# A change to a kernel

A Trainium2 kernel in raw Bass. Each change is traced through the code before it is run; then its result is given, and at the end why.

## The inputs

From the reference program:

~~~python
kernel_name = 'mk_perceiver_d2_seqx_r4_8350c2'
~~~

The reference program's inputs, by name, type and shape:

~~~text
x: float32 [32, 32, 256]
ctx_1024: float32 [32, 257, 256]
itok_BxS_8_8191: int32 [32, 32]
itok_BxS2_1_8191: int32 [32, 257]
mask_BxSxS2_if1: int32 [32, 32, 257]
L0_xattn_W_q: float32 [256, 256]
L0_xattn_W_k: float32 [256, 256]
L0_xattn_W_v: float32 [256, 256]
L0_xattn_W_o: float32 [256, 256]
L0_attn_w_qkv: float32 [256, 768]
L0_attn_b_qkv: float32 [768]
L0_attn_w_out: float32 [256, 256]
L0_attn_b_out: float32 [256]
L0_ffn_w_gate: float32 [768, 256]
L0_ffn_w_up: float32 [768, 256]
L0_ffn_w_down: float32 [256, 768]
L1_xattn_edge_index: int32 [2, 16]
L1_xattn_Wq: float32 [256, 256]
L1_xattn_bq: float32 [256]
L1_xattn_Wk: float32 [256, 256]
L1_xattn_bk: float32 [256]
L1_xattn_Wv: float32 [256, 256]
L1_xattn_bv: float32 [256]
L1_attn_lt_w_in: float32 [768, 256]
L1_attn_lt_b_in: float32 [768]
L1_attn_lt_w_out: float32 [256, 256]
L1_attn_lt_b_out: float32 [256]
L1_attn_st_w_in: float32 [768, 256]
L1_attn_st_b_in: float32 [768]
L1_attn_st_w_out: float32 [256, 256]
L1_attn_st_b_out: float32 [256]
L1_attn_protos: float32 [8, 256]
L1_attn_fus_w: float32 [256, 512]
L1_attn_fus_b: float32 [256]
L1_ffn_router_weight: float32 [256, 8]
L1_ffn_w1: float32 [8, 256, 704]
L1_ffn_w2: float32 [8, 352, 256]
~~~

## The kernel

This version passes the check below. Parts that the changes do not touch are left out, as marked.

~~~python
from contextlib import ExitStack
import math
import numpy as np
import concourse.bass as bass
from concourse import mybir
F32 = mybir.dt.float32
I32 = mybir.dt.int32
I16 = mybir.dt.int16
BF16 = mybir.dt.bfloat16
ALU = mybir.AluOpType
ACT = mybir.ActivationFunctionType
AX = mybir.AxisListType
NB, SQ, D, SK = 32, 32, 256, 257
NH, DH = 16, 16
P = 128
NT = NB * SQ // P
BT = P // SQ
KT = D // P
NG = NH // 4
FF = 768
FT = FF // P
QB = 32
NE, FE = 8, 352
FCH = [(0, 128), (128, 128), (256, 96)]
T_ALL = NT * P
MB = (2 * T_ALL - NE) // P + NE
XR = D + NE
ROUND = 1.5 * 2.0 ** 23
BIG = 3e38
FAR = 2.0 ** 16
LN_EPS = 1e-5
# ... lines 32 to 43 left out
def at_least(eng, sem, value):
    if isinstance(value, int) and value <= 0:
        return
    eng.wait_ge(sem, value)
# ... lines 48 to 53 left out
        self.start, self.per, self.first = self.base + self.n, per, first
# ... lines 55 to 64 left out
    def link(self, eng, ins):
        eng.wait_ge(self.sem, self.done(ins))
class Uses:
    def __init__(self, order):
        self.index, self.first = {}, {}
# ... lines 70 to 76 left out
    def __init__(self, tensor, at=0):
        self.tensor, self.at = tensor, at
# ... lines 79 to 83 left out
        piece = self.tensor[0:shape[0], self.at:self.at + held]
# ... lines 85 to 91 left out
def build(nc, a, out):
    with ExitStack() as ctx:
        def sb(name, shape, dt=F32, where=ctx):
            return where.enter_context(nc.sbuf_tensor(name, shape, dt))
        def sem(name):
            return ctx.enter_context(nc.semaphore(name))
        psum = ctx.enter_context(nc.psum_tensor("psum", [P, 8, 512], F32))
        bank = [psum[:, i, :] for i in range(8)]
# ... lines 100 to 144 left out
        ratio, cx, segment, tiles, first_own, second_own = [], [], [], [], [], []
# ... lines 146 to 161 left out
        self.last = cst[0:16, C_LAST:C_LAST + 16]
        self.half = cst[:, C_HALF:C_HALF + 16]
# ... lines 164 to 182 left out
        self.below = cst[:, E_BELOW:E_BELOW + P]
# ... lines 184 to 202 left out
def distance_attention(nc, block, a, sb_, own_sems, given_back, gone, sem, ratio_sem, psum, bank, c, cst, x, w, loaded, x_loaded, wn, late, early):
    with ExitStack() as own:
        def sb(name, shape, dt=F32):
            return sb_(name, shape, dt, own)
        PER = NBLK // (BT * (NT - 2))
        N = NT * BT
        round_by = sb("round_by", [P, 1])
# ... lines 210 to 218 left out
        bias = [sb(f"bias{i}", [P, NG, SK]) for i in range(2)]
# ... lines 220 to 222 left out
        prob = [sb(f"prob{i}", [P, NG, SK]) for i in range(2)]
        mx, negm = sb("mx", [P, BT, NG]), sb("negm", [P, BT, NG])
        esum, rden = [sb(f"esum{i}", [P, BT, NG]) for i in range(2)], sb("rden", [P, BT, NG])
        pT = [sb(f"pT{i}", [P, NG, 2, P]) for i in range(2)]
# ... lines 227 to 230 left out
        oT, xn, xT = sb("oT", [P, KT, P]), sb("xn", [P, D]), sb("xT", [P, KT, P])
        stat, mv, rstd = sb("stat", [P, 6]), sb("mv", [P, 2]), sb("rstd", [P, 1])
        veps = sb("veps", [P, 1])
# ... lines 234 to 239 left out
        st = Steps(sem("xa_dve_steps"))
# ... lines 241 to 246 left out
        negm_ready, p_ready = sem("negm_ready"), sem("p_ready")
        pt_full, pt_done = sem("pt_full"), [sem("pt0_done"), sem("pt1_done")]
        pv_done, keys_read = sem("pv_done"), sem("keys_read")
        var_ready, rstd_ready, xn_ready = sem("var_ready"), sem("rstd_ready"), sem("xn_ready")
# ... lines 251 to 264 left out
        ratio = RatioAttention(nc, lambda name, shape: (late if name[0:-1] in IN_LATE else early).take(shape),
                               lambda name: ratio_sem("ra_" + name), psum, bank, c, x, w, loaded)
# ... lines 267 to 293 left out
        def _(act):
# ... lines 295 to 310 left out
            def exps(n, g):
# ... lines 312 to 319 left out
                nc.scalar.activation(prob[n % 2][:, g, :], s_sb[n % 2][:, g, :], ACT.Exp,
                                     bias=negm[:, b, g:g + 1], accum_out=esum[t % 2][:, b, g:g + 1]) \
# ... lines 322 to 514 left out
        def _(dve):
# ... lines 516 to 519 left out
            def norm(t):
                dve.wait_ge(rstd_ready, t + 1)
                at_least(dve, misc_full, uses["xT", t - 1] if t > 0 else 0)
                nc.vector.tensor_scalar(xn[:], x[:, t, :], mv[:, 0:1], rstd[:], ALU.subtract, ALU.mult) \
                    .then_inc(xn_ready, 1)
# ... lines 525 to 552 left out
            def copy_turned(n):
# ... lines 554 to 558 left out
                dve.wait_ge(p_ready, 4 * n + 4)
# ... lines 560 to 564 left out
            def denominators(t):
                dve.wait_ge(p_ready, 4 * BT * (t + 1))
# ... lines 567 to 572 left out
            def own_heads_of(t):
# ... lines 574 to 576 left out
                src = oo[:].rearrange("p (n h q) -> p n h q", n=BT * KT, h=2)
# ... lines 578 to 656 left out
        def _(pool):
            nc.gpsimd.memset(round_by[:], ROUND).then_inc(round_set, 1)
            pool.wait_ge(round_set, 1)
            pool.wait_ge(cst_loaded, 16)
            def root(t):
                pool.wait_ge(var_ready, t + 1)
                nc.gpsimd.tensor_tensor(rstd[:], veps[:], c.half[:, 0:1], ALU.pow).then_inc(rstd_ready, 1)
# ... lines 664 to 708 left out
        ins = nc.tensor.transpose(dst[:, P * k:P * k + P], src[:, P * k:P * k + P], c.ident)
# ... lines 710 to 719 left out
        ins = nc.tensor.matmul(dst[:, 0:D], lhs_T[:, k, :], weight[:, k, :], start=(k == 0), stop=(k == n - 1))
    return ins
def spread_heads(eng, kbd, kT, head):
    src = kT[:].rearrange("p (b k) -> p b k", b=BT)
# ... lines 724 to 756 left out
def turn_blocks(nc, pT, prob):
    return nc.vector.transpose(pT[:].rearrange("p n q -> p (n q)"), prob[:].rearrange("p n k -> p (n k)"))
# ... lines 759 to 762 left out
        own, at = slice(SQ * h, SQ * h + SQ), DH * (h % 2)
        ins = nc.vector.tensor_tensor(
            o[own, :].rearrange("p (b i d) -> p i b d", b=BT, i=NG),
            shares(src)[own, :, :, at:at + DH],
            rden[own, :].rearrange("p (i b) -> p i b", b=BT).unsqueeze(3).broadcast_to([SQ, NG, BT, DH]), ALU.mult)
# ... lines 768 to 785 left out
class RatioAttention:
    def __init__(self, nc, sb, sem, psum, bank, c, x, w, loaded):
        xn, xT = [sb(f"xn{i}", [P, D]) for i in range(2)], [sb(f"xT{i}", [P, KT, P]) for i in range(3)]
        stat, mv = sb("stat", [P, 6]), [sb(f"mv{i}", [P, 2]) for i in range(2)]
        veps, rstd = [sb(f"veps{i}", [P, 1]) for i in range(2)], [sb(f"rstd{i}", [P, 1]) for i in range(2)]
# ... lines 791 to 795 left out
        square, inverse, num, prob, pT = ([sb(f"{name}{i}", [P, NH, SQ]) for i in range(2)]
# ... lines 797 to 799 left out
        s_banks, x_bank, qk_bank, v_bank, o_banks, y_bank = psum[:, 0:2, :], *bank[4:7], psum[:, 2:4, :], bank[7]
        eps, below = sb("eps", [P, 1]), [sb(f"below{i}", [P, 1]) for i in range(2)]
        st = Steps(sem("dve_steps"))
        below_ready = sem("below_ready")
        each_token = sb("each_token", [P, P])
        consts_set, marked, row_full, row_ready = sem("consts_set"), sem("marked"), sem("row_full"), sem("row_ready")
        var_ready, rstd_ready, xn_ready = sem("var_ready"), sem("rstd_ready"), sem("xn_ready")
# ... lines 807 to 811 left out
        sub_ready, p_ready, pT_ready = sem("sub_ready"), sem("p_ready"), sem("pT_ready")
        o_full, o_read, o_ready, oT_ready = sem("o_full"), sem("o_read"), sem("o_ready"), sem("oT_ready")
        y_full, y_done = sem("y_full"), sem("y_done")
# ... lines 815 to 817 left out
        def root(pool, n):
            pool.wait_ge(var_ready, n + 1)
            nc.gpsimd.tensor_tensor(rstd[n % 2][:], veps[n % 2][:], c.half[:, 0:1], ALU.pow).then_inc(rstd_ready, 1)
        def shift(pool, n):
            pool.wait_ge(rstd_ready, n + 1)
            nc.gpsimd.tensor_scalar(below[n % 2][:], mv[n % 2][:, 0:1], rstd[n % 2][:], -1.0, ALU.mult, ALU.mult) \
                .then_inc(below_ready, 1)
# ... lines 825 to 829 left out
        def pool_step(pool, u):
# ... lines 831 to 833 left out
            if there(u):
                pool.wait_ge(v_done, u + 1)
                at_least(pool, o_full, u - 1)
# ... lines 837 to 844 left out
            if there(u + 1):
                n = u + 1
                pool.wait_ge(s_read, n + 1)
                at_least(pool, p_ready, n - 1)
                for i, half in enumerate(HALVES):
                    pool.wait_ge(inverse_ready, 2 * n + i + 1)
                    nc.gpsimd.tensor_tensor(num[n % 2][:, half, :], square[n % 2][:, half, :],
                                            inverse[n % 2][:, half, :], ALU.mult).then_inc(ratio_ready, 1)
                    pool.wait_ge(ratio_ready, 2 * n + i + 1)
                    nc.gpsimd.tensor_tensor(num[n % 2][:, half, :], num[n % 2][:, half, :],
                                            c.causal.unsqueeze(1).broadcast_to([P, NH // 2, SQ]), ALU.add) \
                        .then_inc(masked_ready, 1)
        def act_own(act, n):
            act.wait_ge(o_full, n + 1)
            at_least(act, o_ready, n)
            nc.scalar.copy(sums[:].rearrange("p (i b) -> p i b", b=BT), shares(o_banks)[:, :, :, 32])
            for h in range(4):
                mine, at = slice(SQ * h, SQ * h + SQ), DH * (h % 2)
# ... lines 863 to 865 left out
        def act_norm(act, n):
            act.wait_ge(below_ready, n - 1)
            act.wait_ge(xn_ready, n)
            at_least(act, xT_full, n - 1)
            nc.scalar.activation(xn[n % 2][:], x[:, n, :], ACT.Identity, bias=below[n % 2][:], scale=rstd[n % 2][:]) \
                .then_inc(xn_ready, 1)
        def act_output(act, n):
            act.wait_ge(y_full, n + 1)
            nc.scalar.copy(x[:, n, :], y_bank[:, 0:D]).then_inc(y_done, 1)
        def act_exp(act, u):
            act.wait_ge(sub_ready, u + 1)
            at_least(act, pT_ready, u - 1)
            nc.scalar.activation(prob[u % 2][:], num[u % 2][:], ACT.Exp).then_inc(p_ready, 1)
        def act_step(act, u):
# ... lines 880 to 890 left out
            if there(u + 2):
# ... lines 892 to 894 left out
                for m in range(KT):
                    at = P * (KT + m)
                    ins = nc.scalar.activation(kT[:, m, :], qk_bank[:, at:at + P], ACT.Identity,
                                               bias=w["ra_bqk"][:, KT + m:KT + m + 1])
                ins.then_inc(k_ready, 1)
                at_least(act, s_full, n - 1)
                for m in range(KT):
                    at = P * m
                    nc.scalar.activation(q2T[n % 2][:, m, :], qk_bank[:, at:at + P], ACT.Square,
                                         bias=w["ra_bqk"][:, m:m + 1])
                    ins = nc.scalar.activation(qm2T[n % 2][:, m, :], qk_bank[:, at:at + P], ACT.Identity,
                                               bias=bq2[:, m:m + 1], scale=-2.0)
# ... lines 907 to 909 left out
            if there(u + 1):
# ... lines 911 to 913 left out
                nc.scalar.activation(in_banks(inverse[n % 2]), s_banks[:, :, D:2 * D], ACT.Identity, bias=eps[:]) \
                    .then_inc(den_ready, 1)
                nc.scalar.activation(in_banks(square[n % 2]), s_banks[:, :, 0:D], ACT.Square, scale=0.5) \
# ... lines 917 to 923 left out
                act_output(act, u - 1)
        def pe_start(pe):
            pe.wait_ge(loaded["ratio"], 16 * len(GROUPS["ratio"]))
            pe.wait_ge(consts_set, 1)
            for k in range(KT):
# ... lines 929 to 939 stand in the diff
                                       stop=(k == KT - 1), skip_group_check=True)
            ins.then_inc(y_full, 1)
        def pe_values(pe, u):
            pe.wait_ge(pT_ready, u + 1)
            pe.wait_ge(vbd_ready, u + 1)
            at_least(pe, o_read, u)
            weigh_values(nc, o_banks, pT[u % 2], vbd[u % 2], c).then_inc(o_full, 1)
        def pe_step(pe, u):
            if there(u + 3):
                n = u + 3
                pe.wait_ge(xn_ready, n + 1)
                at_least(pe, xT_done, n)
                turn_tokens(nc, x_bank, xn[n % 2], c).then_inc(xT_full, 1)
# ... lines 953 to 970 left out
            if there(u - 1):
                pe_output(pe, u - 1)
            if there(u):
                pe_values(pe, u)
        def norm_stats(dve, n):
            i = n % 2
            st.link(dve, nc.vector.bn_stats(stat[:], x[:, n, :]))
            at_least(dve, xn_ready, n - 1)
            st.link(dve, nc.vector.bn_aggr(mv[i][:], stat[:]))
            nc.vector.tensor_scalar(veps[i][:], mv[i][:, 1:2], LN_EPS, None, ALU.add).then_inc(var_ready, 1)
        def norm_apply(dve, n):
            i = n % 2
            dve.wait_ge(rstd_ready, n + 1)
            at_least(dve, xT_full, n - 1)
            nc.vector.tensor_scalar(xn[i][:], x[:, n, :], mv[i][:, 0:1], rstd[i][:], ALU.subtract, ALU.mult) \
                .then_inc(xn_ready, 1)
        def features(dve, n):
            dve.wait_ge(o_read, n + 1)
            st.link(dve, nc.vector.reciprocal(rden[:], sums[:]))
            nc.vector.tensor_tensor(
# ... lines 991 to 993 left out
                ALU.mult).then_inc(o_ready, 1)
            dve.wait_ge(o_ready, n + 1)
            at_least(dve, y_full, n - 1)
            to_features(nc, oT[n % 2], o).then_inc(oT_ready, 1)
        def off_maximum(dve, n):
            here = num[n % 2]
            for i, half in enumerate(HALVES):
                dve.wait_ge(masked_ready, 2 * n + i + 1)
                ins = nc.vector.tensor_reduce(mx[:, half], here[:, half, :], AX.X, ALU.max)
# ... lines 1003 to 1008 stand in the diff
            st.done(nc.vector.memset(each_token[:], 1.0))
            st.done(nc.vector.tensor_copy(wide[:], w["ra_bv"][:].broadcast_to([P, KT, P])))
            st.link(dve, nc.vector.tensor_scalar(bq2[:], w["ra_bqk"][:, 0:KT], -2.0, None, ALU.mult))
            dve.sem_inc(consts_set, 1)
        def dve_row(dve):
            dve.wait_ge(row_full, 1)
            nc.vector.tensor_tensor(row[:], qk_bank[:, 0:D], w["ra_bo"][:], ALU.add).then_inc(row_ready, 1)
        def dve_step(dve, u):
            if there(u - 1):
                features(dve, u - 1)
            if there(u):
                off_maximum(dve, u)
# ... lines 1021 to 1029 stand in the diff
                for half in HALVES:
                    nc.vector.reciprocal(inverse[n % 2][:, half, :], inverse[n % 2][:, half, :]) \
                        .then_inc(inverse_ready, 1)
        self.root, self.norm_stats, self.norm_apply = root, norm_stats, norm_apply
        self.pool_start, self.pe_start, self.dve_start, self.dve_row = pool_start, pe_start, dve_start, dve_row
# ... lines 1035 to 1057 stand in the diff
    unit, raw, squashed = sb("unit", [P, 1]), sb("raw", [P, 1]), sb("squashed", [P, 1])
# ... lines 1059 to 1064 stand in the diff
    act_steps = Steps(fsem("act_steps"))
    wt_full, wt_done = fsem("wt_full"), fsem("wt_done")
    veps_ready, rstd_ready = fsem("veps_ready"), fsem("rstd_ready")
    top_ready, top_turned = fsem("top_ready"), fsem("top_turned")
# ... lines 1069 to 1078 stand in the diff
    context = ContextAttention(nc, a, lambda name, shape: (wn_left if wn_left.has(shape) else shared).take(shape),
                               lambda name: sem("cx_" + name), bank, c, x, w, loaded, cx, Region(used_up))
    DOWN = [bank[7], bank[6]]
    def integers(piece):
        return piece.bitcast(I16).rearrange("p (n two) -> p n two", two=2)[:, :, 0]
    def piece_of(n):
        n %= 2 * FT
        return n // 2, n % 2
    def turned(copy, n):
        src = RING[n % len(RING)].rearrange("p (j o) -> p j o", j=4)
        if n < 6:
            dst = (w_gate_T, w_up_T)[n // 3]
            return copy(dst[:].rearrange("p k (o q) -> p (k o) q", q=P)[:, 4 * (n % 3):4 * (n % 3) + 4, :], src)
        i = n - 6
        return copy(w_down_T[:].rearrange("p f (o q) -> p (f o) q", q=P)[:, 4 * i:4 * i + 4, :], src)
    @block.sync
    def _(sp):
        sp.wait_ge(given_back, 1)
        sp.wait_ge(ratio.o_full, NT)
# ... lines 1098 to 1102 left out
            sp.dma_start(cx.rows[t][:], a["ctx_tiles"][t]).then_inc(cx.rows_loaded[t], 16)
        sp.wait_ge(wt_full, 9)
        context.rows_load(sp)
        sp.wait_ge(top_ready, O + 1)
        context.tiles_load(sp)
    @block.gpsimd
# ... lines 1109 to 1114 stand in the diff
            nc.gpsimd.tensor_tensor(rstd[:, at], veps[:, at], c.half[:, at], ALU.pow).then_inc(rstd_ready, 1)
        context.pool_start(pool)
        for u in range(-4, NT - 3):
            context.pool(pool, u)
        segment.pool_start(pool)
# ... lines 1120 to 1122 left out
    def _(act):
        def to_integers(piece, i):
            return nc.scalar.activation(piece, piece, ACT.Identity, bias=round_by[:], scale=inv[:, i:i + 1])
        def evict(n):
            act.wait_ge(gu_full, n + 1)
            m, h = piece_of(n)
            dst = (gate, up)[n // (2 * FT)]
            nc.scalar.copy(dst[:, m, 512 * h:512 * h + 512], bank[2 + n % 6][:]).then_inc(gu_done, 1)
        def turned_weights(first, count):
            for n in range(first, first + count):
                act.wait_ge(wt_full, n + 1)
                turned(nc.scalar.copy, n).then_inc(wt_done, 1)
        act.wait_ge(given_back, 1)
        ratio.act_own(act, NT - 2)
        turned_weights(0, 6)
        ratio.act_exp(act, NT - 1)
# ... lines 1139 to 1148 stand in the diff
            src = bank[i % 2][:].rearrange("p (j k t) -> p j k t", j=2, k=KT)
            for j in range(2):
                at = P * (2 * i + j)
                ins = nc.scalar.copy(xT[:, :, at:at + P], src[:, j, :, :])
            ins.then_inc(xT_done, 1)
        nc.scalar.activation(squashed[:], scale[:, X:X + 1], ACT.Sigmoid)
# ... lines 1155 to 1179 stand in the diff
                to_integers(gate[:, m, T // 4 * q:T // 4 * (q + 1)], O).then_inc(o_1, 1)
        for u in range(-3, NT + 1):
            context.act(act, u)
            if u >= NT - 2:
                segment.act(act, u - NT - 1)
    @block.tensor
    def _(pe):
# ... lines 1187 to 1193 left out
        def turn_weights(first, count):
            for n in range(first, first + count):
                at_least(pe, wt_done, n - len(RING) + 1)
                for j in range(4):
                    if n < 6:
                        i = 4 * (n % 3) + j
                        src = wgu[:, n // 3, :].rearrange("p (o k q) -> p k o q", o=FT, k=KT)[:, i // FT, i % FT, :]
                    else:
                        i = 4 * (n - 6) + j
                        src = wgu[:, 2, :].rearrange("p (o f q) -> p f o q", o=KT, f=FT)[:, i // KT, i % KT, :]
                    ins = nc.tensor.transpose(RING[n % len(RING)][:, P * j:P * j + P], src, c.ident)
                ins.then_inc(wt_full, 1)
        pe.wait_ge(given_back, 1)
        for done in (ratio.xT_done, ratio.qk_done, ratio.v_done, ratio.s_read):
            pe.wait_ge(done, NT)
# ... lines 1209 to 1218 stand in the diff
            at_least(pe, xT_done, i - 1)
            for j in range(2):
                ins = turn_tokens(nc, bank[i % 2][:, D * j:D * j + D], xn[:, 2 * i + j, :], c)
            ins.then_inc(xT_full, 1)
        for n in range(4 * FT):
# ... lines 1224 to 1232 left out
            if n == 2 * FT:
                spread_top(G)
        spread_top(U)
        spread_top(H)
# ... lines 1237 to 1241 left out
        spread_top(O)
# ... lines 1243 to 1247 left out
        for t in range(NT):
            at_least(pe, added, t - 1)
            for f in range(FT):
                if t % (NT // 4) == 0:
                    pe.wait_ge(o_ready, FT * (4 * t // NT) + f + 1)
                ins = nc.tensor.matmul(DOWN[t % 2][:, 0:D], gate[:, f, P * t:P * t + P], w_down_T[:, f, :],
                                       start=(f == 0), stop=(f == FT - 1))
            ins.then_inc(y_full, 1)
# ... lines 1256 to 1265 left out
        pe.wait_ge(context.y_done, NT)
    @block.vector
    def _(dve):
        def magnitude(i, n, piece):
            return nc.vector.tensor_reduce(peak[:, i, n:n + 1], piece, AX.XY if len(piece.shape) == 3 else AX.X,
                                           ALU.max, apply_absolute_value=True)
        def top_of(i, n):
            nc.vector.tensor_reduce(top[:, i:i + 1], peak[:, i, 0:n], AX.X, ALU.max).then_inc(top_ready, 1)
        def most_of(i):
            dve.wait_ge(top_turned, i + 1)
            nc.vector.tensor_reduce(most[0:1, i:i + 1], turned_top, AX.X, ALU.max).then_inc(most_ready, 1)
        def set_scale(i, by):
            dve.wait_ge(topall_full, i + 1)
            st.link(dve, nc.vector.tensor_scalar(scale[:, i:i + 1], topall, by, 1e-12, ALU.mult, ALU.max))
        def scales(i, unit_of=None):
            if unit_of is None:
                set_scale(i, 1.0 / 32767.0)
                nc.vector.reciprocal(inv[:, i:i + 1], scale[:, i:i + 1]).then_inc(scale_set[i], 1)
            else:
                set_scale(i, share[:, i:i + 1])
                st.link(dve, nc.vector.reciprocal(raw[:], scale[:, i:i + 1]))
                nc.vector.tensor_tensor(inv[:, i:i + 1], raw[:], unit_of, ALU.mult).then_inc(scale_set[i], 1)
        def stats_of(first, last):
            for t in range(first, last):
                ins = nc.vector.bn_stats(stats[:, t, :], x[:, t, :])
            st.link(dve, ins)
        def variance(i, first, last):
# ... lines 1293 to 1328 stand in the diff
            dve.wait_ge(gu_done, n + 1)
            m, h = piece_of(n)
            ins = magnitude(G, n, gate[:, m, 512 * h:512 * h + 512])
        st.link(dve, ins)
        top_of(G, 2 * FT)
# ... lines 1334 to 1355 stand in the diff
                st.link(dve, largest_up(FT - 1))
                top_of(U, FT)
        st.link(dve, ins)
        top_of(H, FT)
# ... lines 1360 to 1373 stand in the diff
        most_of(O)
        scales(O, unit[:])
        context.dve_consts(dve)
        segment.dve_row(dve)
        def rounded(q):
            for m in range(FT):
                dve.wait_ge(o_1, FT * q + m + 1)
                piece = gate[:, m, T // 4 * q:T // 4 * (q + 1)]
                nc.vector.tensor_scalar(piece, piece, ROUND, scale[:, O:O + 1], ALU.subtract, ALU.mult) \
                    .then_inc(o_ready, 1)
        def add(t):
            dve.wait_ge(y_full, t + 1)
# ... lines 1386 to 1407 left out
        for u in range(1, NT + 1):
# ... lines 1409 to 1412 left out
            if u in (3, 4):
                dve.wait_ge(context.y_done, u - 2)
# ... lines 1415 to 1420 left out
class ContextAttention:
    def __init__(self, nc, a, sb, sem, bank, c, x, w, loaded, cx, far_from):
        SCALE = D ** -0.5
        xn, xT = [sb(f"xn{i}", [P, D]) for i in range(2)], [sb(f"xT{i}", [P, KT, P]) for i in range(2)]
        stat, mv = sb("stat", [P, 6]), [sb(f"mv{i}", [P, 2]) for i in range(2)]
        veps, rstd = [sb(f"veps{i}", [P, 1]) for i in range(2)], [sb(f"rstd{i}", [P, 1]) for i in range(2)]
        far = [far_from.take([P, BT, KT, SK]) for i in range(2)], [far_from.take([P, BT, 2, D]) for i in range(2)]
        ctxT, rows = cx.turned + far[0], cx.rows + far[1]
        last = sb("last", [P, NT, D])
# ... lines 1430 to 1433 left out
        prob, esum = [sb(f"prob{i}", [P, SK]) for i in range(2)], [sb(f"esum{i}", [P, 1]) for i in range(2)]
        rden = [sb(f"rden{i}", [P, 1]) for i in range(2)]
        pT, mix, mixT = sb("pT", [P, 2, P]), sb("mix", [P, D]), sb("mixT", [P, KT, P])
        x_bank, k_bank, s_bank, p_bank, a_bank, m_bank, y_bank, c_bank = bank[0:8]
        st = Steps(sem("dve_steps"))
        consts_set, fold_full, fold_done, consts_done = (sem("consts_set"), sem("fold_full"), sem("fold_done"),
# ... lines 1440 to 1442 left out
        var_ready, rstd_ready, xn_ready = sem("var_ready"), sem("rstd_ready"), sem("xn_ready")
# ... lines 1444 to 1446 left out
        m_full, m_done, y_full, y_done = sem("m_full"), sem("m_done"), sem("y_full"), sem("y_done")
        bias_added = sem("bias_added")
        def rows_load(sp):
            for n in range(NT):
                sp.dma_start(last[:, n, :], a["ctx_rows"][n].unsqueeze(1).broadcast_to([BT, SQ, D])) \
# ... lines 1452 to 1462 left out
        def pool_step(pool, u):
            if there(u + 4):
                n = u + 4
                pool.wait_ge(var_ready, n + 1)
                nc.gpsimd.tensor_tensor(rstd[n % 2][:], veps[n % 2][:], c.half[:, 0:1], ALU.pow) \
                    .then_inc(rstd_ready, 1)
            if there(u + 3):
                n = u + 3
                pool.wait_ge(xn_ready, n + 1)
# ... lines 1472 to 1476 left out
        def act_step(act, u):
# ... lines 1478 to 1482 left out
            if there(u):
                act.wait_ge(nb_ready, u + 1)
                at_least(act, mix_ready, u - 1)
                nc.scalar.activation(prob[u % 2][:], s_bank[:, 0:SK], ACT.Exp, bias=nb[u % 2][:], scale=SCALE,
                                     accum_out=esum[u % 2][:]).then_inc(e_ready, 1)
            if there(u - 1):
                n = u - 1
                act.wait_ge(m_full, n + 1)
                at_least(act, y_full, n)
                nc.scalar.copy(mixT[:], m_bank[:, 0:D].rearrange("p (k t) -> p k t", k=KT)).then_inc(m_done, 1)
            if there(u + 2):
# ... lines 1494 to 1497 left out
                for m in range(KT):
                    nc.scalar.activation(qk[n % 2][:, m, :], k_bank[:, P * m:P * m + P], ACT.Identity,
                                         bias=column[:, m:m + 1])
                nc.scalar.activation(qb[n % 2][:], k_bank[:, D:D + 1], ACT.Identity, bias=offset[:], scale=SCALE) \
                    .then_inc(k_done, 1)
            if there(u):
                act.wait_ge(p_full, u + 1)
                at_least(act, a_full, u)
                nc.scalar.copy(pT[:], p_bank[:, 0:2 * P].rearrange("p (i t) -> p i t", i=2)).then_inc(p_done, 1)
        def pe_start(pe):
# ... lines 1508 to 1514 left out
            pe.wait_ge(consts_set, 1)
            first = True
            for i, (left, right) in enumerate(((w["cx_k"], w["cx_bq"]), (w["cx_q"], w["cx_bk"]))):
                for m in range(KT):
                    for k in range(KT):
                        nc.tensor.matmul(y_bank[:, KT * i + m:KT * i + m + 1], left[:, k, P * m:P * m + P],
                                         right[:, k:k + 1], start=first, stop=True, skip_group_check=True)
                        first = False
# ... lines 1523 to 1526 left out
        def pe_step(pe, u):
            if there(u + 3):
                n = u + 3
                pe.wait_ge(xn_ready, n + 1)
                at_least(pe, xT_done, n)
                turn_tokens(nc, x_bank, xn[n % 2], c).then_inc(xT_full, 1)
# ... lines 1533 to 1567 left out
            if there(u - 1):
# ... lines 1569 to 1571 left out
                project_tokens(nc, y_bank, mixT, w["cx_v"]).then_inc(y_full, 1)
# ... lines 1573 to 1582 left out
        def norm_stats(dve, n):
# ... lines 1584 to 1587 left out
            nc.vector.tensor_scalar(veps[i][:], mv[i][:, 1:2], LN_EPS, None, ALU.add).then_inc(var_ready, 1)
        def norm_apply(dve, n):
            i = n % 2
            dve.wait_ge(rstd_ready, n + 1)
            at_least(dve, xT_full, n - 1)
            nc.vector.tensor_scalar(xn[i][:], x[:, n, :], mv[i][:, 0:1], rstd[i][:], ALU.subtract, ALU.mult) \
                .then_inc(xn_ready, 1)
        def dve_start(dve):
            dve.wait_ge(loaded["cross"], 16 * len(GROUPS["cross"]))
            nc.vector.tensor_copy(bias_wide[:], w["cx_bq"][:].unsqueeze(2).broadcast_to([P, KT, P])) \
                .then_inc(consts_set, 1)
# ... lines 1599 to 1604 left out
        def dve_step(dve, u):
            if there(u + 1):
# ... lines 1607 to 1613 left out
                nc.vector.tensor_tensor(nb[i][:], qb[i][:], mx[:], ALU.subtract).then_inc(nb_ready, 1)
            if there(u - 1):
                n = u - 1
                dve.wait_ge(y_full, n + 1)
                dve.wait_ge(bias_added, n + 1)
                nc.vector.scalar_tensor_tensor(x[:, n, :], y_bank[:, 0:D], rden[n % 2][:], x[:, n, :], ALU.mult,
                                               ALU.add).then_inc(y_done, 1)
# ... lines 1621 to 1633 left out
        self.fold_done, self.consts_done, self.y_full = fold_done, consts_done, y_full
        self.y_done = y_done
class SegmentAttention:
    def __init__(self, nc, in_wn, in_shared, sem, psum, bank, c, x, w, loaded):
# ... lines 1638 to 1640 left out
        def sb(name, shape):
            return (in_wn if name in IN_WN or name[0:-1] in IN_WN else in_shared).take(shape)
        column, xT = in_shared.take([P, KT]), in_shared.take([P, NT, KT, P])
        self.turned, self.kept_end = xT, in_shared.at
        U = 2 * NT
        kinds = ("lt", "st")
        xn = [sb(f"xn{i}", [P, D]) for i in range(2)]
        stat, mv = sb("stat", [P, 6]), [sb(f"mv{i}", [P, 2]) for i in range(2)]
        veps, rstd = [sb(f"veps{i}", [P, 1]) for i in range(2)], [sb(f"rstd{i}", [P, 1]) for i in range(2)]
# ... lines 1650 to 1652 left out
        score, prob = [sb(f"score{i}", [P, NH, SQ]) for i in range(2)], [sb(f"prob{i}", [P, NH, SQ]) for i in range(2)]
        pT, mx = [sb(f"pT{i}", [P, NH, SQ]) for i in range(2)], sb("mx", [P, NH])
# ... lines 1655 to 1657 left out
        lmax, first, chosen = sb("lmax", [P, 1]), sb("first", [P, NE]), sb("chosen", [P, 1])
# ... lines 1659 to 1662 left out
        f_bank, v_bank, y_bank = bank[0], bank[1], bank[4]
# ... lines 1664 to 1667 left out
        y_part, others_part = y_bank[:, 0:D], y_bank[:, D:D + P]
        st = Steps(sem("dve_steps"))
        var_ready, rstd_ready, xn_ready = sem("var_ready"), sem("rstd_ready"), sem("xn_ready")
        consts_set, marked = sem("consts_set"), sem("marked")
# ... lines 1672 to 1674 left out
        y_full, y_ready, short_ready = sem("y_full"), sem("y_ready"), sem("short_ready")
# ... lines 1676 to 1678 left out
        p_ready, pT_ready = sem("p_ready"), sem("pT_ready")
        o_full, o_read, o_ready, oT_ready = sem("o_full"), sem("o_read"), sem("o_ready"), sem("oT_ready")
# ... lines 1681 to 1696 left out
        def root(pool, t):
            pool.wait_ge(var_ready, t + 1)
            nc.gpsimd.tensor_tensor(rstd[t % 2][:], veps[t % 2][:], c.half[:, 0:1], ALU.pow) \
                .then_inc(rstd_ready, 1)
# ... lines 1701 to 1708 left out
        def pool_step(pool, u):
# ... lines 1710 to 1718 left out
            if s == 1 and there(t + 1):
                pool.wait_ge(xn_ready, t + 2)
# ... lines 1721 to 1731 left out
        def act_own(act, n):
            act.wait_ge(o_full, n + 1)
# ... lines 1734 to 1740 left out
        def act_exp(act, n):
            act.wait_ge(sub_ready, n + 1)
            at_least(act, pT_ready, n - 1)
            nc.scalar.activation(prob[n % 2][:], score[n % 2][:], ACT.Exp).then_inc(p_ready, 1)
        def act_y(act, t):
            act.wait_ge(y_full, t + 1)
            at_least(act, short_ready, t)
            for m in range(KT):
                ins = nc.scalar.activation(yT[:, m, :], y_part[:, P * m:P * m + P], ACT.Identity,
                                           bias=column[:, m:m + 1])
# ... lines 1751 to 1754 left out
        def act_step(act, u):
# ... lines 1756 to 1762 left out
            if there(u + 2, U):
                n = u + 2
                bias = w[kinds[s] + "_bqk"]
                act.wait_ge(qk_full, n + 1)
                at_least(act, kbd_ready, n)
                for m in range(KT):
                    at = P * (KT + m)
                    ins = nc.scalar.activation(kT[:, m, :], qk_bank[:, at:at + P], ACT.Identity,
                                               bias=bias[:, KT + m:KT + m + 1])
                ins.then_inc(k_ready, 1)
                at_least(act, s_full, n - 1)
                for m in range(KT):
                    ins = nc.scalar.activation(qT[n % 2][:, m, :], qk_bank[:, P * m:P * m + P], ACT.Identity,
                                               bias=bias[:, m:m + 1])
# ... lines 1777 to 1912 left out
        def off_maximum(dve, n):
# ... lines 1914 to 1937 left out
        def turn(dve, n):
            dve.wait_ge(p_ready, n + 1)
            at_least(dve, o_full, n - 1)
            turn_blocks(nc, pT[n % 2], prob[n % 2]).then_inc(pT_ready, 1)
# ... lines 1942 to 1994 left out
        self.features, self.off_maximum, self.dve_turn, self.short, self.add = features, off_maximum, turn, short, add
# ... lines 1996 to 2032 left out
def experts(nc, block, a, sb_, region, sem, bank, c, x, w, loaded, segment, ex, given_back, out):
    if True:
        def sb(name, shape, dt=F32):
            return region.take(shape, dt)
# ... lines 2037 to 2042 left out
        RING = 4
        stats, mv = kept("stats", [P, NT, 6]), kept("mv", [P, NT, 2])
        veps, rstd = kept("veps", [P, NT]), kept("rstd", [P, NT])
        xn, xT = kept("xn", [P, NT, D]), segment.turned
        logit, raw, prob = sb("logit", [P, NT, NE]), sb("raw", [P, NT, NE]), sb("prob", [P, NT, NE])
        rest, tie, hot = sb("rest", [P, NT, NE]), sb("tie", [P, NT, NE]), sb("hot", [P, 2, NT, NE])
        both, most, which = sb("both", [P, NT, NE], BF16), sb("most", [P, NT]), sb("which", [P, NT])
        most_rest, sum_ready = sb("most_rest", [P, NT]), esem("sum_ready")
        route = sb("route", [P, NT, NE])
        below, ones = kept("below", [P, P], BF16), kept("ones", [P, P], BF16)
        iota, k_exact = kept("iota", [P, P], BF16), esem("counts_ready")
        nearly, n_blocks = sb("nearly", [P, NE]), sb("n_blocks", [P, NE])
        earlier, first = sb("earlier", [P, NE, NE]), sb("first", [P, NE])
# ... lines 2056 to 2063 left out
        last, after = sb("last", [P, NE]), sb("after", [P, MB, NE])
# ... lines 2065 to 2072 left out
        y_bank, rT_bank, gT_bank, o_bank = bank[0:2], bank[2:4], bank[4:6], bank[6:8]
        logits, ranks, told_bank = bank[1][:, 0:NT * NE], bank[6][:, 0:(NT + 1) * NE], bank[4][:, 0:2 * MB]
        st = Steps(esem("dve_steps"))
# ... lines 2076 to 2078 left out
        veps_ready, rstd_ready, xn_ready = esem("veps_ready"), esem("rstd_ready"), esem("xn_ready")
# ... lines 2080 to 2088 left out
        weight_ready, o_full, o_ready = esem("weight_ready"), esem("o_full"), esem("o_ready")
# ... lines 2090 to 2477 left out
    ratio = 2.0 ** (-8.0 / NH)
# ... lines 2479 to 2562 left out
~~~

## The check

Each version is built for the chip and then run in the instruction-level simulator with its race detector on. The run must end, and the outputs must be finite and agree with the reference within bounds. A version can fail by a data race, a semaphore race, a deadlock, NaN or inf, wrong values, a read of memory that it has not written, or a refusal by the build. The simulator fills memory that was never written with NaN and refuses most reads of bytes that still belong to an earlier tile. The race detector takes semaphore waits and drains, with what follows from them, as order. Queue order serves between TensorE's matmuls and transposes, except in the row-tile case below; on another engine it does not order a compute instruction's write after an earlier compute instruction's read, whatever the distance. It also counts as data races, when nothing orders them, two engines on one PSUM bank and 32-partition quadrant, reads included; two matmuls from different row tiles of one tiling mode into one bank and quadrant; and two Pool instructions in which different Q7 cores both read or both write the same 16 partitions, the cores being counted from each operand's start partition. A wait on an engine's compute instruction covers its earlier compute instructions. Most reads of SBUF or PSUM bytes last written under another tensor's name are refused, padding included.

## Change 1, to the kernel above

~~~diff
--- before.py
+++ after.py
@@ -929,11 +929,15 @@
                 ins = nc.tensor.matmul(qk_bank[:, 0:D], wide[:, k, :], w["ra_o"][:, k, :], start=(k == 0),
                                        stop=(k == KT - 1))
             ins.then_inc(row_full, 1)
-        def pe_output(pe, n):
+        def pe_residual(pe, n):
             at_least(pe, y_done, n)
             pe.wait_ge(row_ready, 1)
             nc.tensor.matmul(y_bank[:, 0:D], c.ident, x[:, n, :], start=True, stop=False, skip_group_check=True)
             nc.tensor.matmul(y_bank[:, 0:D], each_token[0:1, :], row[0:1, :], start=False, stop=False, skip_group_check=True)
+        def pe_output(pe, n):
+            pe_residual(pe, n)
+            pe_features(pe, n)
+        def pe_features(pe, n):
             pe.wait_ge(oT_ready, n + 1)
             for k in range(KT):
                 ins = nc.tensor.matmul(y_bank[:, 0:D], oT[n % 2][:, k, :], w["ra_o"][:, k, :], start=False,
@@ -1003,6 +1007,10 @@
             st.link(dve, ins)
             nc.vector.tensor_tensor(here[:], here[:], mx[:].unsqueeze(2).broadcast_to(flat), ALU.subtract) \
                 .then_inc(sub_ready, 1)
+        def turn(dve, n):
+            dve.wait_ge(p_ready, n + 1)
+            at_least(dve, o_full, n - 1)
+            turn_blocks(nc, pT[n % 2], prob[n % 2]).then_inc(pT_ready, 1)
         def dve_start(dve):
             dve.wait_ge(loaded["ratio"], 16 * len(GROUPS["ratio"]))
             st.done(nc.vector.memset(eps[:], 1e-6))
@@ -1021,9 +1029,7 @@
             if there(u + 5):
                 norm_stats(dve, u + 5)
             if there(u):
-                dve.wait_ge(p_ready, u + 1)
-                at_least(dve, o_full, u - 1)
-                turn_blocks(nc, pT[u % 2], prob[u % 2]).then_inc(pT_ready, 1)
+                turn(dve, u)
             if there(u + 1):
                 n = u + 1
                 dve.wait_ge(den_ready, n + 1)
@@ -1035,23 +1041,26 @@
         self.pool, self.act, self.pe, self.dve = pool_step, act_step, pe_step, dve_step
         self.act_own, self.act_exp, self.pe_output, self.pe_values = act_own, act_exp, pe_output, pe_values
         self.dve_features, self.act_output = features, act_output
+        self.dve_off_maximum, self.dve_turn = off_maximum, turn
         self.xT_done, self.qk_done, self.v_done, self.s_read, self.o_full = xT_done, qk_done, v_done, s_read, o_full
-        self.y_done = y_done
+        self.y_done, self.y_full, self.y_part = y_done, y_full, y_bank[:, 0:D]
+        self.pe_residual, self.pe_features = pe_residual, pe_features
 def quantised_ffn(nc, block, given_back, a, sb_, sem, bank, c, x, w, loaded, wn, cx, ratio, shared, segment):
     def sb(name, shape, dt=F32):
         return sb_("ff_" + name, shape, dt)
     def fsem(name):
         return sem("ff_" + name)
     T = NT * P
+    FIRST, BY_ACT = NT - 1, 6
     stats, mv = sb("stats", [P, NT, 6]), sb("mv", [P, NT, 2])
-    veps, rstd = sb("veps", [P, NT]), sb("rstd", [P, NT])
+    veps, rstd, below = sb("veps", [P, NT]), sb("rstd", [P, NT]), sb("below", [P, BY_ACT])
     xn, xT = sb("xn", [P, NT, D]), shared.take([P, KT, T])
     gate, used_up = shared.take([P, FT, T]), sb("used_up", [P, FT * T + 2 * KT * FF])
     mostly_dead = Region(used_up)
     up = mostly_dead.take([P, FT, T])
-    FIRST = NT - 2
     RING = [bank[i] for i in (4, 5, 6, 0, 1)]
     sig = xn[:].rearrange("p (i t) d -> p i (t d)", i=2)
+    TOKEN_HALVES = (slice(0, T // 2), slice(T // 2, T))
     X, G, U, H, O = range(5)
     peak, top, most = sb("peak", [P, 5, 2 * FT]), sb("top", [P, 5]), sb("most", [1, 5])
     scale, inv, share = sb("scale", [P, 5]), sb("inv", [P, 5]), sb("share", [P, 5])
@@ -1059,6 +1068,8 @@
     w_gate_T, w_up_T = mostly_dead.take([P, KT, FF]), mostly_dead.take([P, KT, FF])
     w_down_T = sb("w_down_T", [P, FT, D])
     round_by, ones = sb("round_by", [P, 1]), sb("ones", [P, P])
+    raise_by, clip_at, minus = sb("raise_by", [P, 1]), sb("clip_at", [P, 1]), sb("minus", [P, 1])
+    LARGEST = 65535.0 / 65536.0
     turned_top, topall = bank[0][0:1, 0:P], bank[0][:, P:P + 1]
     wn_left = Region(wn[:].rearrange("p n q -> p (n q)"), segment.kept)
     st = Steps(fsem("dve_steps"))
@@ -1069,10 +1080,11 @@
     most_ready, topall_full = fsem("most_ready"), fsem("topall_full")
     x_normed, x_1, xn_ready, xT_full, xT_done = (fsem("x_normed"), fsem("x_1"), fsem("xn_ready"), fsem("xT_full"),
                                                  fsem("xT_done"))
+    below_ready, y_seen, minus_set = fsem("below_ready"), fsem("y_seen"), fsem("minus_set")
     gu_full, gu_done = fsem("gu_full"), fsem("gu_done")
     scale_set = [fsem(f"scale_set{i}") for i in range(5)]
     consts_set, gate_1, sig_ready, up_1 = fsem("consts_set"), fsem("gate_1"), fsem("sig_ready"), fsem("up_1")
-    sig_used, h_1, o_1, o_ready, y_full = (fsem("sig_used"), fsem("h_1"), fsem("o_1"), fsem("o_ready"),
+    h_made, h_1, o_1, o_ready, y_full = (fsem("h_made"), fsem("h_1"), fsem("o_1"), fsem("o_ready"),
                                              fsem("y_full"))
     added = fsem("added")
     shared.at = max(shared.at, segment.ahead)
@@ -1109,6 +1121,8 @@
     def _(pool):
         nc.gpsimd.memset(round_by[:], ROUND).then_inc(consts_set, 1)
         nc.gpsimd.memset(ones[:], 1.0).then_inc(consts_set, 1)
+        nc.gpsimd.memset(raise_by[:], 192.0).then_inc(consts_set, 1)
+        nc.gpsimd.memset(clip_at[:], 192.0 + LARGEST).then_inc(consts_set, 1)
         ratio.pool(pool, NT - 1)
         for i, at in enumerate((slice(0, FIRST), slice(FIRST, NT))):
             pool.wait_ge(veps_ready, i + 1)
@@ -1139,10 +1153,15 @@
         ratio.act_output(act, NT - 2)
         ratio.act_own(act, NT - 1)
         turned_weights(6, 3)
+        act.wait_ge(below_ready, 1)
+        for t in range(BY_ACT):
+            nc.scalar.activation(xn[:, t, :], x[:, t, :], ACT.Identity, bias=below[:, t:t + 1],
+                                 scale=rstd[:, t:t + 1]).then_inc(x_normed, 1)
+        act.wait_ge(y_seen, 1)
         ratio.act_output(act, NT - 1)
-        act.wait_ge(consts_set, 2)
+        act.wait_ge(consts_set, 4)
         act.wait_ge(scale_set[X], 1)
-        for i in range(NT // 2):
+        for i in (1, 3):
             to_integers(xn[:, 2 * i:2 * i + 2, :], X).then_inc(x_1, 1)
         for i in range(NT // 2):
             act.wait_ge(xT_full, i + 1)
@@ -1155,25 +1174,37 @@
         for n in range(2 * FT + 1):
             evict(n)
         act.wait_ge(scale_set[G], 1)
-        for m in range(FT):
+        def squash(m, at):
+            return nc.scalar.activation(sig[:, m % 2, at], integers(gate[:, m, at]), ACT.Sigmoid, scale=scale[:, G:G + 1])
+        for i, half in enumerate(TOKEN_HALVES):
+            act.wait_ge(gate_1, i + 1)
+            squash(0, half).then_inc(sig_ready, 1)
+        evict(2 * FT + 1)
+        for m in range(1, FT):
             act_steps.link(act, to_integers(gate[:, m, :], G))
-            at_least(act, sig_used, m - 1)
-            nc.scalar.activation(sig[:, m % 2, :], integers(gate[:, m, :]), ACT.Sigmoid, scale=scale[:, G:G + 1]) \
-                .then_inc(sig_ready, 1)
-            if m > 0:
-                evict(2 * FT + 2 * m)
+            at_least(act, h_made, m - 1)
+            if m < FT - 1:
+                squash(m, slice(0, T)).then_inc(sig_ready, 1)
+            else:
+                act_steps.link(act, squash(m, slice(0, T)))
+            evict(2 * FT + 2 * m)
             evict(2 * FT + 2 * m + 1)
+        last_sig = sig[:, (FT - 1) % 2, :]
+        act_steps.link(act, nc.scalar.activation(last_sig, last_sig, ACT.Identity, bias=raise_by[:]))
+        nc.scalar.activation(last_sig, last_sig, ACT.Relu, bias=clip_at[:], scale=-1.0).then_inc(sig_ready, 1)
         act.wait_ge(scale_set[U], 1)
         for m in range(2):
             to_integers(up[:, m, :], U).then_inc(up_1, 1)
         act.wait_ge(scale_set[H], 1)
-        for m in range(FT):
+        for m in range(1, FT - 1):
             to_integers(gate[:, m, :], H).then_inc(h_1, 1)
-            if m + 2 < FT:
-                to_integers(up[:, m + 2, :], U).then_inc(up_1, 1)
+            to_integers(up[:, m + 1, :], U).then_inc(up_1, 1)
             if m == FT - 3:
                 context.act_start(act)
                 segment.act_start(act)
+        act.wait_ge(minus_set, 1)
+        nc.scalar.activation(gate[:, FT - 1, :], gate[:, FT - 1, :], ACT.Identity, bias=round_by[:], scale=minus[:]) \
+            .then_inc(h_1, 1)
         act.wait_ge(scale_set[O], 1)
         for q in range(4):
             for m in range(FT):
@@ -1209,10 +1240,11 @@
         turn_weights(0, 6)
         ratio.pe_output(pe, NT - 2)
         ratio.pe_values(pe, NT - 1)
+        ratio.pe_residual(pe, NT - 1)
         turn_weights(6, 3)
-        ratio.pe_output(pe, NT - 1)
+        ratio.pe_features(pe, NT - 1)
         pe.wait_ge(wt_done, 9)
-        pe.wait_ge(consts_set, 2)
+        pe.wait_ge(consts_set, 4)
         spread_top(X)
         for i in range(NT // 2):
             pe.wait_ge(xn_ready, i + 1)
@@ -1293,36 +1325,48 @@
             for t in range(first, last):
                 ins = nc.vector.bn_aggr(mv[:, t, :], stats[:, t, :])
             st.link(dve, ins)
-            nc.vector.tensor_scalar(veps[:, first:last], mv[:, first:last, 1], LN_EPS, None, ALU.add) \
-                .then_inc(veps_ready, 1)
-        def normed(i, first, last):
-            dve.wait_ge(rstd_ready, i + 1)
-            for t in range(first, last):
-                ins = nc.vector.tensor_scalar(xn[:, t, :], x[:, t, :], mv[:, t, 0:1], rstd[:, t:t + 1],
-                                              ALU.subtract, ALU.mult)
-            st.link(dve, ins)
+            nc.vector.tensor_scalar(veps[:, first:last], mv[:, first:last, 1], LN_EPS, None, ALU.add)                 .then_inc(veps_ready, 1)
+        def normed(t, src):
+            return nc.vector.tensor_scalar(xn[:, t, :], src, mv[:, t, 0:1], rstd[:, t:t + 1], ALU.subtract, ALU.mult)
+        def to_integers(piece, i):
+            return nc.vector.tensor_scalar(piece, piece, inv[:, i:i + 1], ROUND, ALU.mult, ALU.add)
         dve.wait_ge(given_back, 1)
-        ratio.dve(dve, NT - 1)
+        ratio.dve_features(dve, NT - 2)
+        ratio.dve_off_maximum(dve, NT - 1)
+        dve.wait_ge(ratio.y_done, 2)
+        stats_of(0, 2)
+        ratio.dve_turn(dve, NT - 1)
         dve.wait_ge(ratio.y_done, FIRST)
-        stats_of(0, FIRST)
+        stats_of(2, FIRST)
         variance(0, 0, FIRST)
         ratio.dve_features(dve, NT - 1)
-        normed(0, 0, FIRST)
+        dve.wait_ge(rstd_ready, 1)
+        nc.vector.scalar_tensor_tensor(below[:], mv[:, 0:BY_ACT, 0], -1.0, rstd[:, 0:BY_ACT], ALU.mult, ALU.mult)             .then_inc(below_ready, 1)
+        for t in range(BY_ACT, FIRST):
+            ins = normed(t, x[:, t, :])
+        st.link(dve, ins)
+        dve.wait_ge(ratio.y_full, NT)
+        nc.vector.bn_stats(stats[:, FIRST, :], ratio.y_part).then_inc(y_seen, 1)
+        dve.wait_ge(y_seen, 1)
+        variance(1, FIRST, NT)
+        dve.wait_ge(x_normed, 4)
+        magnitude(X, 0, xn[:, 0:4, :])
+        dve.wait_ge(rstd_ready, 2)
         dve.wait_ge(ratio.y_done, NT)
-        stats_of(FIRST, NT)
-        variance(1, FIRST, NT)
-        magnitude(X, 0, xn[:, 0:FIRST, :])
-        normed(1, FIRST, NT)
-        st.link(dve, magnitude(X, 1, xn[:, FIRST:NT, :]))
+        st.link(dve, normed(FIRST, x[:, FIRST, :]))
+        dve.wait_ge(x_normed, BY_ACT)
+        st.link(dve, magnitude(X, 1, xn[:, 4:NT, :]))
         top_of(X, 2)
         most_of(X)
         scales(X)
         dve.wait_ge(scale_set[X], 1)
         for i in range(NT // 2):
-            dve.wait_ge(x_1, i + 1)
             piece = xn[:, 2 * i:2 * i + 2, :]
-            nc.vector.tensor_scalar(piece, piece, ROUND, scale[:, X:X + 1], ALU.subtract, ALU.mult) \
-                .then_inc(xn_ready, 1)
+            if i % 2 == 0:
+                st.link(dve, to_integers(piece, X))
+            else:
+                dve.wait_ge(x_1, i // 2 + 1)
+            nc.vector.tensor_scalar(piece, piece, ROUND, scale[:, X:X + 1], ALU.subtract, ALU.mult)                 .then_inc(xn_ready, 1)
         context.dve_start(dve)
         segment.dve_start(dve)
         for n in range(2 * FT):
@@ -1334,22 +1378,35 @@
         most_of(G)
         scales(G)
         dve.wait_ge(scale_set[G], 1)
+        for half in TOKEN_HALVES:
+            to_integers(gate[:, 0, half], G).then_inc(gate_1, 1)
         st.link(dve, nc.vector.tensor_scalar(share[:, H:H + 1], scale[:, G:G + 1], 1.0 / 32767.0, None, ALU.mult))
         def largest_up(m):
             dve.wait_ge(gu_done, 2 * FT + 2 * m + 2)
             return magnitude(U, m, up[:, m, :])
+        def rounded_sig(m, at):
+            return nc.vector.tensor_scalar(sig[:, m % 2, at], sig[:, m % 2, at], 192.0, 192.0, ALU.add, ALU.subtract)
         for m in range(FT):
-            dve.wait_ge(sig_ready, m + 1)
-            st.link(dve, nc.vector.tensor_scalar(sig[:, m % 2, :], sig[:, m % 2, :], 192.0, 192.0, ALU.add, ALU.subtract))
-            if m == FT - 1:
+            least = (ALU.min, ALU.subtract)[m == FT - 1]
+            if m == 0:
+                for i, half in enumerate(TOKEN_HALVES):
+                    dve.wait_ge(sig_ready, i + 1)
+                    ins = rounded_sig(0, half)
+                st.link(dve, ins)
+            elif m < FT - 1:
+                dve.wait_ge(sig_ready, m + 2)
+                st.link(dve, rounded_sig(m, slice(0, T)))
+            else:
                 most_of(U)
-            st.link(dve, nc.vector.scalar_tensor_tensor(gate[:, m, :], sig[:, m % 2, :], 65535.0 / 65536.0,
-                                                        integers(gate[:, m, :]), ALU.min, ALU.mult))
+                dve.wait_ge(sig_ready, m + 2)
+            if m == 0:
+                dve.wait_ge(gate_1, 2)
+            nc.vector.scalar_tensor_tensor(gate[:, m, :], sig[:, m % 2, :], LARGEST, integers(gate[:, m, :]), least,
+                                           ALU.mult).then_inc(h_made, 1)
+            dve.wait_ge(h_made, m + 1)
             if m == FT - 1:
                 scales(U)
             ins = magnitude(H, m, gate[:, m, :])
-            if m + 2 < FT:
-                ins.then_inc(sig_used, 1)
             if m < FT - 1:
                 ins = largest_up(m)
             if m == FT - 2:
@@ -1360,14 +1417,17 @@
         most_of(H)
         scales(H, scale[:, G:G + 1])
         dve.wait_ge(scale_set[H], 1)
-        dve.wait_ge(scale_set[U], 1)
-        st.link(dve, nc.vector.tensor_tensor(unit[:], scale[:, H:H + 1], scale[:, U:U + 1], ALU.mult))
-        st.link(dve, nc.vector.tensor_scalar(share[:, O:O + 1], unit[:], 1.0 / 32767.0, None, ALU.mult))
+        st.link(dve, to_integers(gate[:, 0, :], H))
         for m in range(FT):
-            dve.wait_ge(h_1, m + 1)
+            at_least(dve, h_1, m)
             dve.wait_ge(up_1, m + 1)
             st.link(dve, nc.vector.tensor_tensor(gate[:, m, :], integers(gate[:, m, :]), integers(up[:, m, :]),
                                                  ALU.mult))
+            if m == 0:
+                nc.vector.tensor_scalar(minus[:], inv[:, H:H + 1], -1.0, None, ALU.mult).then_inc(minus_set, 1)
+                dve.wait_ge(scale_set[U], 1)
+                st.link(dve, nc.vector.tensor_tensor(unit[:], scale[:, H:H + 1], scale[:, U:U + 1], ALU.mult))
+                st.link(dve, nc.vector.tensor_scalar(share[:, O:O + 1], unit[:], 1.0 / 32767.0, None, ALU.mult))
             ins = magnitude(O, m, gate[:, m, :])
         st.link(dve, ins)
         top_of(O, FT)
~~~

### Trace

1. Hunks in order.
- `pe_output` splits into `pe_residual` and `pe_features` (`y_bank` = bank 7).
- `turn` is factored out of `dve_step`; new exports include `y_full`, `y_part`.
- `FIRST` goes from 6 to 7; new: `BY_ACT = 6`, `below` [P,6], `raise_by`, `clip_at`, `minus`, `TOKEN_HALVES`.
- Semaphores: `below_ready`, `y_seen`, `minus_set` new; `sig_used` becomes `h_made`.
- Pool: two more memsets, `consts_set` reaches 4.
- ACT: norms tiles 0..5, rounds pieces 1 and 3, new sigmoid loop, clip of the last `sig`, H loop over 1..4, `minus` pass.
- PE: residual of tile 7 moves ahead of `turn_weights(6, 3)`.
- DVE: reordered statistics, `bn_stats` from PSUM, own `to_integers`, new G and H sections.
Constants: NT = 8, FT = 6, T = 1024.

2. PE, bank 7. Does the early residual overwrite unread output? `at_least(pe, y_done, 7)` covers `act_output(6)`, and ACT reaches that before `act_own(7)`, needing only `y_full` 7. Turns n = 6, 7, 8 use RING[1], RING[2], RING[3] = banks 5, 6, 0, so the open accumulation in bank 7 keeps its bits. The printed `pe_residual` has no wait for the writer of `x[:, 7]`; PE turned `xn` of tile 7 earlier, which follows a read of it.

3. DVE opening. The old `ratio.dve(dve, 7)` ran `features(6)`, `off_maximum(7)`, turn(7); `there(u + 5)` and `there(u + 1)` are false. Lines 1021 to 1028 are partly left out. The new code calls the same three. `stats_of(0, 2)` follows `y_done >= 2`, `stats_of(2, 7)` follows `y_done >= 7`. Does `y_done` 7 need DVE work placed later? It needs `oT_ready` 7, from `features(6)`, which is first, and, through `act_exp(7)` ahead of it on ACT, `sub_ready` 8, from `off_maximum(7)`, which is second. No cycle forms.

4. ACT norm. `below` reads `mv[:, 0:6, 0]` (linked in `variance`) and `rstd` after `rstd_ready >= 1`; ACT waits `below_ready`, so `rstd[:, 0:7]` is ordered too. The Pool slices `slice(0, 7)`, `slice(7, 8)` follow `FIRST`; `c.half` has 16 columns. `x*rstd - mean*rstd` equals the old norm up to rounding. ACT's `turned_weights(6, 3)` needs PE's turns, which need `y_done` 7 and `wt_done` 2..4, all earlier on ACT.

5. `y_seen`. DVE waits `ratio.y_full >= 8`, reads bank 7, increments `y_seen`. ACT waits `y_seen >= 1` before its copy from bank 7, so the two reads never overlap. DVE's own `wait_ge(y_seen, 1)` orders `bn_aggr`. The copy to `x[:, 7]` is exact, so the statistics match. `normed(7)` waits `rstd_ready` 2 and `y_done` 8; `magnitude(X, 1, xn[:, 4:8])` follows `x_normed >= 6` and both links. `magnitude(X, 0)` is covered by the later link.

6. X rounding. DVE rounds pieces 0, 2; ACT rounds 1, 3 with `x_1` = 1, 2. DVE waits `i // 2 + 1`: 1 at i = 1, 2 at i = 3. Both writers follow `scale_set[X]`, downstream of the magnitude reads. DVE's `mult` then `add` may round twice where ACT's fused form rounds once: an integer can differ by one in 32767, rarely.

7. G loop counts. `sig_ready`: 1, 2 for the halves of m = 0; 3..6 for m = 1..4; 7 from the Relu. DVE waits `m + 2`: 3 at m = 1, 7 at m = 5. Evicts: 0..12, then 13, then 14..23, as before. `largest_up(0)` needs `gu_done` 14, given by evict(13). `squash(0, half)` waits `gate_1` 1, 2.
Slot reuse: ACT at m waits `h_made >= m - 1`, the product of m − 2, last reader of `sig[m % 2]`: m = 2 waits 1, m = 5 waits 4. At m = 1 no wait exists; `sig[:, 1]` is `xn` tiles 4..7, last read by PE turns, and ACT waited `xT_full` 4. DVE's overwrite of `gate[:, m]` follows `sig_ready`, hence the squash read.

8. Cycle through `most_of(U)` at m = 5? At m = 4 DVE runs `largest_up(5)`, needing `gu_done` 24; ACT at m = 5 needs only `h_made` 4 before evicts 22, 23. The Relu follows those. PE's `spread_top(U)` body is left out; the order `most_of(U)`, `scales(U)` is unchanged. Nothing blocks.

9. Clip arithmetic. 192 has ulp 2^-16, so `192 + LARGEST` is exact. After `raise_by`, s' = 192 + r. Relu(−s' + 192 + L) = max(L − r, 0). With `least = subtract`: max(L − r, 0) − L = −min(r, L). So `gate[:, 5]` holds the negated product. `magnitude` takes absolute values. The H pass multiplies by `minus` = −`inv[H]`, restoring the sign. In-place ACT steps are linked; the constants follow `consts_set >= 4`.

10. H section. `h_1`: m = 1..4 give 1..4, the `minus` pass gives 5; DVE waits `h_1 >= m`. `gate[:, 0]` is rounded by DVE after `scale_set[H]` and linked. `up_1`: 1, 2, then up 2..5 give 3..6; DVE waits `m + 1`. `minus_set` comes at DVE m = 0, needing `up_1` 1 only. `context.act_start` at m = 3 stays at the same point; its body is left out. `unit` reads `scale[U]` after its wait and is written before `scales(O, unit)`.

11. Same-engine write after read on DVE. Does `to_integers(gate[:, 0, half], G)` follow the `magnitude(G)` reads? The link before `top_of(G)` covers them. `to_integers(gate[:, 0], H)` follows `magnitude(H, 0)`: `st.link(dve, ins)` before `top_of(H, FT)` waits on `magnitude(H, 5)`, covering earlier ones. `peak[:, U]` is linked at m = 4. In the O loop the last `st.link` covers all magnitudes.

12. Removed `then_inc(sig_used)`. At m = 0..3 no instruction now carries it, and no wait names it. `gate_1` reaches 2 and is waited at 1, 2 on ACT and 2 on DVE; each semaphore added has a single incrementing engine, so each wait has one meaning. `consts_set` is waited only at its full value 4.

13. Legality and space. `bn_stats` with one PSUM input, [P,256] fp32, is a VectorE read of PSUM, which the Trainium skill, "PSUM — Partial Sum Buffer", allows. Pointer scale and bias on ACT appear elsewhere in the kernel. `scalar_tensor_tensor` inputs all start at partition 0. Growth is four tiny tensors; the total cannot be formed.

14. DVE reads of `x[:, 0:7]` against later writers: unchanged and far downstream of `scale_set`. ACT's new reads of `x[:, 0:6]` follow its own copies through `y_done` 7 → `variance` → Pool → `below_ready`; later writes of `x` follow DVE's `x_normed >= 6`. Bank 7's next writer is the gate/up matmul (n = 5) or a `spread_top`-ordered step, behind `scale_set[X]`, which follows `y_done` 8.

15. Weighing. No printed line yields a certain fault. The riskiest new access is DVE's read of bank 7 beside ACT's copy, closed by `act.wait_ge(y_seen, 1)` and `dve.wait_ge(ratio.y_full, NT)`. Residual risks are an ordering in omitted lines and SBUF space. The forecast is a pass.

Verdict before the run: it passes the check (chance of passing: 77 in 100).

### Result

The version passed the check.

## Why change 1 passed

A near version failed with a data race:

~~~text
PsumBankConflict: PSUM bank conflict (core 0): Activation READ(psum) and the earlier DVE READ(psum) both use PSUM bank 7, partitions 0-31, and nothing orders them: the earlier instruction is DVE instruction #658 and engine Activation is only synchronized with DVE instructions through #656.
Prior Instruction I-7159 : DVE BNStats wait:S[ra_y_full]>=8 out=[dt.float32@ff_stats_set+42:[[48, 128], [1, 6]]] in=[dt.float32@psum_set+3584:[[4096, 128], [1, 256]]]  update:S[ff_dve_steps]++1
Current Instruction I-6086 : ACT TensorCopy wait:S[ra_y_full]>=8 out=[dt.float32@x_set+1792:[[2048, 128], [1, 256]]] in=[dt.float32@psum_set+3584:[[4096, 128], [1, 256]]]  update:S[ra_y_done]++1
~~~

From that version to this one:

~~~diff
--- before.py
+++ after.py
@@ -1081,5 +1081,5 @@
     x_normed, x_1, xn_ready, xT_full, xT_done = (fsem("x_normed"), fsem("x_1"), fsem("xn_ready"), fsem("xT_full"),
                                                  fsem("xT_done"))
-    below_ready, minus_set = fsem("below_ready"), fsem("minus_set")
+    below_ready, y_seen, minus_set = fsem("below_ready"), fsem("y_seen"), fsem("minus_set")
     gu_full, gu_done = fsem("gu_full"), fsem("gu_done")
     scale_set = [fsem(f"scale_set{i}") for i in range(5)]
@@ -1158,4 +1158,5 @@
             nc.scalar.activation(xn[:, t, :], x[:, t, :], ACT.Identity, bias=below[:, t:t + 1],
                                  scale=rstd[:, t:t + 1]).then_inc(x_normed, 1)
+        act.wait_ge(y_seen, 1)
         ratio.act_output(act, NT - 1)
         act.wait_ge(consts_set, 4)
@@ -1346,10 +1347,12 @@
         st.link(dve, ins)
         dve.wait_ge(ratio.y_full, NT)
-        st.link(dve, nc.vector.bn_stats(stats[:, FIRST, :], ratio.y_part))
+        nc.vector.bn_stats(stats[:, FIRST, :], ratio.y_part).then_inc(y_seen, 1)
+        dve.wait_ge(y_seen, 1)
         variance(1, FIRST, NT)
         dve.wait_ge(x_normed, 4)
         magnitude(X, 0, xn[:, 0:4, :])
         dve.wait_ge(rstd_ready, 2)
-        st.link(dve, normed(FIRST, ratio.y_part))
+        dve.wait_ge(ratio.y_done, NT)
+        st.link(dve, normed(FIRST, x[:, FIRST, :]))
         dve.wait_ge(x_normed, BY_ACT)
         st.link(dve, magnitude(X, 1, xn[:, 4:NT, :]))
~~~

The riskiest new access is DVE's `bn_stats` on `ratio.y_part`, which is `y_bank[:, 0:D]` in bank 7, the bank that ACT copies out in `ratio.act_output(act, NT - 1)`. Both readers are released by the same event, `y_full` reaching 8, so that wait orders each after PE and neither after the other.

The deciding rule is in the check and in the Trainium skill, "PSUM — Partial Sum Buffer": two engines on one bank and quadrant collide, read against read included. Message and skill agree.

In the near version `bn_stats` (I-7159) incremented only `ff_dve_steps`, which ACT never waits on, and the copy (I-6086) waited only `ra_y_full >= 8`; both read `psum_set+3584` = 7 × 512. The passing version puts `.then_inc(y_seen, 1)` on the `bn_stats` and `act.wait_ge(y_seen, 1)` before the copy.

The near version held a second read of the bank, `normed(FIRST, ratio.y_part)`, which the message does not name; `y_seen` alone would likely not have ordered it (not run). The passing version reads `x[:, FIRST, :]` instead, after `dve.wait_ge(ratio.y_done, NT)`. The pass is a simulator result; the chip was not run.

The trace in hindsight. Step 5 decided it: `y_seen` separates the two reads of bank 7, and `y_done` 8 orders `normed(7)`. Step 14 holds through its first half but names an alternative that the printed lines do not give: "Bank 7's next writer is the gate/up matmul (n = 5) or a `spread_top`-ordered step"; `turned_top` and `topall` lie in `bank[0]`, so the printed lines give only `bank[2 + n % 6]` at n = 5. Step 3 is false in saying that lines 1021 to 1028 are partly left out: the kernel marks lines 1021 to 1029 as standing in the diff, and the hunk at 1021 prints all nine. Step 10's "same point" holds for m = 3 only: the pass over `up[:, 5]` came before `context.act_start` and now comes after it. Steps 8, 10 and 14 rested on left-out lines, and step 2 closed the read of `x[:, 7]` on a left-out writer. The pass settles, for the check, the SBUF space, the double rounding of step 6 and those orderings.

To carry over. When a change lets a second engine read a PSUM bank directly, check that the two readers are ordered against each other, because a shared wait on the matmul's semaphore orders neither. List every read of that bank by the new engine and confirm the signal covers the last one.
